# A change to a kernel

A Trainium2 kernel in raw Bass. Each change is traced through the code before it is run; then its result is given, and at the end why.

## The inputs

From the reference program:

~~~python
kernel_name = 'mk_prb_d1_jaxref_r4_a31bfd'
_drawn_inputs = setup_inputs
def setup_inputs(seed: int=0):
    np.random.seed(seed)
    _w = jnp.asarray
    def _L0_attn_setup():
        import jax, jax.numpy as jnp
        import numpy as np
        import math
        B, L, D_MODEL = (2, 512, 256)
        NUM_HEADS = 16
        FEATURE_DIM = 16
        HEAD_DIM = D_MODEL // NUM_HEADS
        EPS = 1e-12
        def taylor_exp(x):
            d = x.shape[-1]
            r2 = math.sqrt(2.0)
            rd = math.sqrt(d)
            rrd = math.sqrt(rd)
            x2 = (x[..., :, None] * x[..., None, :]).reshape(*x.shape[:-1], d * d) / r2
            ones = jnp.ones_like(x[..., :1])
            return jnp.concatenate([ones, x / rrd, x2 / rd], axis=-1)
        key = jax.random.key(seed)
        k0, k1, k2, k3, k4 = jax.random.split(key, 5)
        hidden_states = jax.random.normal(k0, (B, L, D_MODEL), dtype=jnp.float32)
        s = 1.0 / math.sqrt(D_MODEL)
        Wq = jax.random.normal(k1, (FEATURE_DIM * NUM_HEADS, D_MODEL), dtype=jnp.float32) * s
        Wk = jax.random.normal(k2, (FEATURE_DIM * NUM_HEADS, D_MODEL), dtype=jnp.float32) * s
        Wv = jax.random.normal(k3, (NUM_HEADS * HEAD_DIM, D_MODEL), dtype=jnp.float32) * s
        Wo = jax.random.normal(k4, (D_MODEL, NUM_HEADS * HEAD_DIM), dtype=jnp.float32) * s
        return {'hidden_states': hidden_states, 'Wq': Wq, 'Wk': Wk, 'Wv': Wv, 'Wo': Wo}
    _L0_attn_in = _L0_attn_setup()
    def _L0_ffn_setup():
        import jax, jax.numpy as jnp
        import numpy as np
        E = 8
        TOP_K = 2
        DIM = 256
        HID = 512
        key = jax.random.key(seed)
        k1, k2, k3, k4, k5 = jax.random.split(key, 5)
        s = 0.02
        x = jax.random.normal(k1, (2, 512, DIM), dtype=jnp.float32)
        Wg = jax.random.normal(k2, (DIM, E), dtype=jnp.float32) * s
        W1 = jax.random.normal(k3, (E, DIM, HID), dtype=jnp.float32) * s
        W2 = jax.random.normal(k4, (E, DIM, HID), dtype=jnp.float32) * s
        W3 = jax.random.normal(k5, (E, HID, DIM), dtype=jnp.float32) * s
        return {'x': x, 'Wg': Wg, 'W1': W1, 'W2': W2, 'W3': W3}
    _L0_ffn_in = _L0_ffn_setup()
    _d = {'L0_attn_hidden_states': _L0_attn_in['hidden_states'], 'L0_attn_Wq': _L0_attn_in['Wq'], 'L0_attn_Wk': _L0_attn_in['Wk'], 'L0_attn_Wv': _L0_attn_in['Wv'], 'L0_attn_Wo': _L0_attn_in['Wo'], 'L0_ffn_Wg': _L0_ffn_in['Wg'], 'L0_ffn_W1': _L0_ffn_in['W1'], 'L0_ffn_W2': _L0_ffn_in['W2'], 'L0_ffn_W3': _L0_ffn_in['W3']}
    _x0 = _d['L0_attn_hidden_states']
    _d['L0_attn_hidden_states'] = jax.random.normal(jax.random.fold_in(jax.random.key(seed), 1), (8, 512, 256), dtype=_x0.dtype)
    del _x0
    return _d
def setup_inputs(seed=0):
    import zlib
    import numpy as np
    out = dict(_drawn_inputs(seed))
    spreads = {}
    factors = {'L0_ffn_Wg': 3.884, 'L0_ffn_W1': 3.387, 'L0_ffn_W2': 3.356, 'L0_ffn_W3': 3.354}
    for name, (base, spread) in spreads.items():
        noise = np.random.default_rng([zlib.crc32(name.encode()), seed]).standard_normal(out[name].shape)
        drawn = base * np.exp(spread * noise) if base else spread * noise
        out[name] = jnp.asarray(drawn.astype(out[name].dtype))
    for name, factor in factors.items():
        out[name] = (out[name] * factor).astype(out[name].dtype)
    return out
~~~

## The kernel

This version passes the check below. Parts that the changes do not touch are left out, as marked.

~~~python
from contextlib import ExitStack
import concourse.bass as bass
from concourse import mybir
P = 128
NTOK = 4096
D = 256
NB = NTOK // P
NBATCH = 8
NE = 8
HID = 512
H = 16
NT = 2 * NB + NE - 1
NEG = -3.0e38
HA = 17
# ... lines 15 to 26 stand in the diff
I32 = mybir.dt.int32
U32 = mybir.dt.uint32
ALU = mybir.AluOpType
ACT = mybir.ActivationFunctionType
AX = mybir.AxisListType
PARTS = ((0, 0), (0, 1), (1, 0))
def slot_a(n):
    b, qd = divmod(n, 4)
    steps = [("v", 0, i) for i in range(4)] if n == 0 else []
    return steps + ([("C", b, 0)] if qd == 0 else [])
def slot_b(n):
    b, qd = divmod(n, 4)
    steps = [("T", b, 0)] if qd == 0 else []
    if n:
        steps.append(("t", (n - 1) // 4, (n - 1) % 4))
    if qd == 0:
        steps.append(("c", b, 2))
    elif qd == 1:
        steps.append(("c", b, 3))
        if b < LAST:
            steps += [("x", b + 1, 0), ("x", b + 1, 1)]
    elif qd == 2:
        if b < LAST:
            steps.append(("c", b + 1, 0))
    else:
# ... lines 52 to 90 stand in the diff
        def signals(*names):
            for n in names:
# ... lines 93 to 95 left out
        class Region:
            def __init__(self, lo, hi):
                self.at, self.hi = lo, hi
            def take(self, name, words, dt=F32, shape=None):
                lo, self.at = self.at, self.at + -(-words // 8) * 8
                assert self.at <= self.hi, (name, self.at, self.hi)
                n = words * 2 if dt == BF16 else words
                t = nc.alloc_sbuf_tensor_at(name, [P, n], dt, offset=org + 4 * lo)[:, :]
                if shape is None:
                    return t
                dims = "abcdef"[:len(shape)]
                return t.rearrange(f"p ({' '.join(dims)}) -> p {' '.join(dims)}", **dict(zip(dims, shape)))
        keep = Region(0, 440)
        ident = keep.take("ident", P)
        glist = keep.take("glist", 72, I32)
# ... lines 111 to 113 left out
        B0, D0, E0 = A0 + 8192, A0 + 16384, A0 + 32768
# ... lines 115 to 117 left out
        W12h = Region(D0, E0).take("w12h", 16384, F32R, (NE * 4, HID))
        W12l = Region(E0, room).take("w12l", 16384, F32R, (NE * 4, HID))
        W12r = Region(E0, room).take("w12r", 16384, F32, (NE * 4, HID))
# ... lines 121 to 160 left out
        ry = Region(E0 + 1024 * UNITS, E0 + 14336)
        xTh = ry.take("xTh", 1024, F32R, (2, 512))
        xTl = ry.take("xTl", 1024, F32R, (2, 512))
        Wqh = ry.take("Wqh", 1024, F32R, (2, 512))
# ... lines 165 to 207 stand in the diff
        ores = out[0:NTOK, :].rearrange("(b i p) c -> b p i c", i=4, p=P)
        signals("c_ones", "c_id", "c_z", "c_cs0", "c_below", "c_one", "c_onesb", "c_trib", "c_iota", "c_ids", "c_p",
                "c_km", "c_b4", "d_z", "d_wqk", "d_wv", "d_wo", *(f"d_xc{i}" for i in range(4)),
                *(f"d_x{i}" for i in range(4)), "d_xn0", "d_xn1", *(f"d_o{i}" for i in range(4)),
# ... lines 212 to 220 stand in the diff
            m, n = MISC[key]
            e.wait_ge(s[f"m{m}"], n)
        def release(i, *key):
            i.then_inc(s[f"m{MISC[key][0]}"], 1)
        def bank(*key):
            return banks[:, 5 + MISC[key][0], :]
        def bb(ap, n=NB):
            return ap.unsqueeze(2).to_broadcast([P, n, NE])
        def be(ap, n=NB):
            return ap.unsqueeze(1).to_broadcast([P, n, NE])
        def unit(n):
            return slice(2 * n, 2 * n + 2)
# ... lines 233 to 236 left out
        def out_sent(e, b):
            e.wait_ge(s[f"d_o{b % 4}"], 32 * (b // 4 + 1))
        def sync_program(e):
# ... lines 240 to 245 left out
            e.dma_start(out[NTOK:NTOK + P, :], zero[:, 0:D]).then_inc(s["d_z"], 16)
# ... lines 247 to 249 left out
            def store_out(b, h):
                done(e, "o", b, h)
                e.dma_start(ores[b][:, 2 * h:2 * h + 2, :], xa[b % 4][:, 2 * h:2 * h + 2, :]).then_inc(s[f"d_o{b % 4}"], 16)
            def load_w12(n):
                e.dma_start(W12r[:, unit(n), :], w12[:, unit(n), :]).then_inc(s[f"d_w{n}"], 16)
            def load_w3(n):
# ... lines 256 to 261 stand in the diff
                if 1 <= b < 6:
# ... lines 263 to 271 stand in the diff
                    store_xn(b + 2)
                if b:
                    store_out(b - 1, 1)
# ... lines 275 to 283 stand in the diff
            e.wait_ge(s["p_av"], NQ)
            for n in range(2, 7):
# ... lines 286 to 298 stand in the diff
            e.affine_select(out=ident[:], in_=ones[:], pattern=[[-1, P]], compare_op=ALU.is_equal, fill=0.0,
                            base=0, channel_multiplier=1).then_inc(s["c_id"], 1)
            e.iota(pidx[:, 0:1], pattern=[[0, 1]], base=0, channel_multiplier=1).then_inc(s["c_p"], 1)
# ... lines 302 to 307 left out
            e.memset(zero[:], 0.0).then_inc(s["c_z"], 1)
            e.memset(onesb[:], 1.0).then_inc(s["c_onesb"], 1)
            e.affine_select(out=trib[:], in_=ones[:], pattern=[[1, P]], compare_op=ALU.is_gt, fill=0.0,
                            base=0, channel_multiplier=-1).then_inc(s["c_trib"], 1)
            e.iota(iota_i[:], pattern=[[1, P]], base=0, channel_multiplier=0).then_inc(s["c_iota"], 1)
            e.iota(ids_i[:], pattern=[[P, NB]], base=-SPARE, channel_multiplier=1).then_inc(s["c_ids"], 1)
            def mask(n):
                for v, sq in ((T0[:, n % 2, :, 0:P], 2), (T1[:, :, 0:P], 4), (T1[:, :, 384:512], 4), (T2[:, :, 0:P], 5)):
# ... lines 316 to 336 stand in the diff
                    e.wait_ge(s["p_gt"], t - GR + 1)
                e.indirect_dma_start(xg[:, t % GR, :], None, xn_d,
                                     bass.IndirectOffsetOnAxis(glist[:, t:t + 1].bitcast(U32), 0)).then_inc(s[f"d_g{t % GR}"], 16)
            def scatter(t):
                e.wait_ge(s["v_yo"], t + 1)
                if t == 0:
                    for b in range(4, NBATCH):
                        out_sent(e, b)
                    e.wait_ge(s["d_z"], 32)
                else:
                    e.wait_ge(s["d_sc"], 16 * t)
# ... lines 348 to 357 stand in the diff
            e.wait_ge(s["d_cw"], 16)
            e.wait_ge(s["d_z"], 32)
# ... lines 360 to 369 stand in the diff
            e.dma_start(wqk_r[:], wqk).then_inc(s["d_wqk"], 16)
            e.dma_start(wv_r[:], wv).then_inc(s["d_wv"], 16)
# ... lines 372 to 392 left out
            def step(kind, b, k):
                if kind == "x":
                    e.wait_ge(s["p_x"], 2 * b + k + 1)
                    if b:
                        e.wait_ge(s["p_qk"], 4 * b)
                    e.activation(xTh[:, k, :], bank("x", b, k), ACT.Copy).then_inc(s["a_xh"], 1)
                elif kind == "c" and k % 2 == 0:
                    e.wait_ge(s["p_qk"], 4 * b + k + 1)
                    release(e.activation(Qs[:, k // 2, :], bank("c", b, k), ACT.Copy), "c", b, k)
                elif kind == "C":
                    e.wait_ge(s["p_c"], b + 1)
                    if b:
                        e.wait_ge(s["p_ct"], b)
                    else:
                        e.wait_ge(s["c_cs0"], 1)
                    release(e.activation(Cs[:, :, 0:HA], bank("C", b, 0)[:, 0:4 * HA].rearrange("p (r c) -> p r c", r=4),
                                         ACT.Copy), "C", b, 0)
                elif kind == "y":
                    e.wait_ge(s["p_y"], 2 * b + k + 1)
                    if b:
                        e.wait_ge(s["p_o"], 2 * b)
                    e.activation(yTh[:, k, :], bank("y", b, k), ACT.Copy).then_inc(s["a_yt"], 1)
            def w12_high(n):
                e.wait_ge(s[f"d_w{n}"], 16)
                e.activation(W12h[:, unit(n), :], W12r[:, unit(n), :], ACT.Copy).then_inc(s["a_wh"], 1)
            def w3_high(n):
                e.wait_ge(s[f"d_t{n}"], 16)
                e.activation(W3h[:, rows(n), :], W3r[:, rows(n), :], ACT.Copy).then_inc(s["a_th"], 1)
# ... lines 421 to 430 left out
            for n in range(NQ):
                b, qd = divmod(n, 4)
                squares0(n)
                for item in slot_a(n):
                    step(*item)
                if 1 <= b < 6 and qd in (1, 3) and 2 * b - 2 + qd // 2 < UNITS:
# ... lines 437 to 443 stand in the diff
                for item in slot_b(n):
                    step(*item)
                squares2(n)
                for item in slot_c(n):
# ... lines 448 to 451 left out
            e.wait_ge(s["v_nt"], 4 * NBATCH)
            e.activation(sm[:, 0, 0, :], sm[:, 0, 1, :], ACT.Silu).then_inc(s["a_warm"], 1)
            def expert_x(t):
                e.wait_ge(s["p_gt"], t + 1)
                if t:
                    e.wait_ge(s["p_g"], t)
                e.activation(xgh[:], banks[:, 4, 0:256].rearrange("p (k n) -> p k n", k=2), ACT.Copy).then_inc(s["a_gt"], 1)
# ... lines 459 to 464 left out
            e.wait_ge(s["p_o"], 2 * NBATCH)
            e.wait_ge(s["d_o2"], 64)
            e.wait_ge(s["a_warm"], 1)
            for t in range(NT + 1):
                if t >= 1:
                    high_s(t - 1)
                if t < NT:
                    e.wait_ge(s["p_h"], t + 1)
                    e.activation(hs[:], banks[:, 2 * (t % 2), :], ACT.Silu).then_inc(s["a_si"], 1)
                if t + 1 < NT:
                    expert_x(t + 1)
                if t + 1 < NE:
# ... lines 477 to 486 stand in the diff
                e.wait_ge(s[name], count[name])
            def stats(b):
# ... lines 489 to 499 left out
                e.tensor_scalar(sm[:, u, 0, :], mv[:, u, :, 1], 1e-5, None, ALU.add).then_inc(s["v_ve"], 1)
            def rsqrt(b):
# ... lines 502 to 505 left out
                e.scalar_tensor_tensor(sm[:, u, 3, :], sm[:, u, 0, :], 0.25, sm[:, u, 2, :], ALU.mult, ALU.mult).then_inc(s["v_nt"], 1)
                e.wait_ge(s["v_nt"], 4 * b + 2)
                e.tensor_tensor(sm[:, u, 3, :], sm[:, u, 3, :], sm[:, u, 1, :], ALU.add).then_inc(s["v_nt"], 1)
                e.wait_ge(s["v_nt"], 4 * b + 3)
                e.reciprocal(sm[:, u, 4, :], sm[:, u, 3, :]).then_inc(s["v_nt"], 1)
            def norm_x(b):
# ... lines 512 to 516 left out
                for t in range(4):
                    i = e.tensor_scalar(xb[:, u, t, :], xa[b % 4][:, t, :], mv[:, u, t, 0:1], sm[:, u, 4, t:t + 1],
                                        ALU.subtract, ALU.mult)
                i.then_inc(s["v_xn"], 1)
            def w_low(n, lo, raw, hi):
# ... lines 522 to 530 stand in the diff
                                ALU.subtract).then_inc(s["v_tl"], 1)
            def copy_yw(n):
# ... lines 533 to 536 left out
                e.tensor_tensor(yw[:, n % 2, :].rearrange("p (i m) -> p i m", i=4), banks[:, 4, :].rearrange("p (i m) -> p i m", i=4),
                                CT[:, n % 4, :].unsqueeze(2).to_broadcast([P, 4, P]), ALU.add).then_inc(s["v_yw"], 1)
            def normalise(b, qd):
# ... lines 540 to 543 left out
                e.tensor_scalar(rd[:, u], y4[:, :, :, 16], 2e-12, None, ALU.add).then_inc(s["v_rd"], 1)
# ... lines 545 to 547 left out
                if b:
                    e.wait_ge(s["p_y"], 2 * (b - 1) + qd // 2 + 1)
# ... lines 550 to 552 left out
            def step(kind, b, k):
                if kind == "x":
                    e.wait_ge(s["a_xh"], 2 * b + k + 1)
                    release(e.tensor_tensor(xTl[:, k, :], bank("x", b, k), xTh[:, k, :].bitcast(F32), ALU.subtract), "x", b, k)
                elif kind == "c" and k % 2:
                    e.wait_ge(s["p_qk"], 4 * b + k + 1)
                    if k == 1 and b:
                        e.wait_ge(s["p_s"], 5 * (4 * b - 2))
                    elif k == 3 and b:
                        e.wait_ge(s["p_s"], 5 * (4 * b))
                    e.wait_ge(s["c_km"], 1)
                    for h in range(2):
                        i = e.tensor_scalar(Ks[:, k // 2, h, :], bank("c", b, k), km[:, h:h + 1], None, ALU.mult)
                    release(i, "c", b, k)
                elif kind == "v":
                    e.wait_ge(s["p_v"], 4 * b + k + 1)
# ... lines 569 to 575 stand in the diff
                elif kind == "T":
                    e.wait_ge(s["p_ct"], b + 1)
                    if b:
                        e.wait_ge(s["v_yw"], 4 * b)
                    i = e.tensor_copy(CT[:], bank("T", b, 0)[:, 0:P].rearrange("p (q i) -> p q i", q=4)[:, :, 0:4])
# ... lines 581 to 586 stand in the diff
                elif kind == "o":
# ... lines 588 to 631 stand in the diff
                then(e.reciprocal(wts[:, 0, :], wts[:, 0, :]))
                then(e.tensor_tensor(wts[:, 1, :], wts[:, 1, :], wts[:, 0, :], ALU.mult))
                then(e.tensor_tensor(cw[:, 0], oh[:, 0], bb(wts[:, 0, :]), ALU.mult))
                then(e.tensor_tensor(cw[:, 1], oh[:, 1], bb(wts[:, 1, :]), ALU.mult))
                then(e.tensor_tensor(cw[:, 0], cw[:, 0], cw[:, 1], ALU.add), "v_cw")
            def experts():
                c72 = cmp[:].rearrange("p (t e) -> p t e", e=NE)
# ... lines 639 to 650 stand in the diff
            norm_x(0)
            e.wait_ge(s["c_p"], 1)
            then(e.tensor_scalar(pidx[:, 1:2], pidx[:, 0:1], 4, 1, ALU.logical_shift_right, ALU.bitwise_and))
            then(e.tensor_copy(km[:, 1:2], pidx[:, 1:2]))
            then(e.tensor_copy(pf[:], pidx[:, 0:1]))
            e.tensor_scalar(km[:, 0:1], km[:, 1:2], -1.0, 1.0, ALU.mult, ALU.add).then_inc(s["c_km"], 1)
            w_low(1, Wql, wqk_r, Wqh)
            w_low(2, Wvl, wv_r, Wvh)
            for item in FIRST:
                step(*item)
            stats(1)
            w_low(3, Wol, wo_r, Woh)
            rsqrt(1)
# ... lines 664 to 713 stand in the diff
                e.tensor_tensor(xgl[:], banks[:, 4, 0:256].rearrange("p (k n) -> p k n", k=2), xgh[:].bitcast(F32),
                                ALU.subtract).then_inc(s["v_gt"], 1)
            def low_s(t):
                e.wait_ge(s["a_st"], t + 1)
                e.tensor_tensor(sTl[:], banks[:, 5, :], sTh[:].bitcast(F32), ALU.subtract).then_inc(s["v_st"], 1)
            def weigh_y(t):
# ... lines 720 to 723 left out
                e.tensor_scalar(yo[:, t % 2, :], banks[:, 6 + t % 2, 0:256], xg[:, t % GR, bass.ds(expert + D, 1)], None,
                                ALU.mult).then_inc(s["v_yo"], 1)
            expert_x(0)
            e.wait_ge(s["v_te"], 1)
            for t in range(NT + 1):
                if t >= 1:
                    low_s(t - 1)
                if t < NT:
                    e.wait_ge(s["a_si"], t + 1)
                    e.wait_ge(s["p_g"], t + 1)
                    e.tensor_tensor(hs[:], banks[:, 2 * (t % 2) + 1, :], hs[:], ALU.mult).then_inc(s["v_mu"], 1)
                if t + 1 < NT:
# ... lines 736 to 741 stand in the diff
            def scores(n, part):
                b, qd = divmod(n, 4)
                g, h = divmod(qd, 2)
# ... lines 745 to 748 left out
                for j, (jm, c0, w, q0) in enumerate(jobs):
                    for r in range(4):
# ... lines 751 to 755 left out
                        rr = slice(32 * r, 32 * r + 32)
# ... lines 757 to 760 left out
            def attend(n):
                b, qd = divmod(n, 4)
# ... lines 763 to 769 left out
                for jm, w, v, mk in ((0, 512, T0[:, n % 2], 1), (1, 384, T1[:, :, 0:384], 2), (3, 128, T1[:, :, 384:512], 3),
                                     (2, 256, T2, 4)):
                    e.wait_ge(s["g_mk"], 4 * n + mk)
                    for r in range(4):
# ... lines 774 to 802 stand in the diff
                    e.wait_ge(s["v_xn"], b + 1)
                    e.wait_ge(s["c_id"], 1)
                    for t in range(4):
                        i = e.transpose(o[:, t * P:(t + 1) * P], xb[:, b % 2, t, k * P:(k + 1) * P], ident[:])
                    i.then_inc(s["p_x"], 1)
                elif kind == "c":
# ... lines 809 to 815 left out
                    i.then_inc(s["p_qk"], 1)
# ... lines 817 to 835 left out
                elif kind == "T":
                    done(e, "C", b, 0)
                    e.transpose(o[:, 0:P], Cs.rearrange("p r c -> p (r c)"), ident[:]).then_inc(s["p_ct"], 1)
# ... lines 839 to 850 left out
                elif kind == "o":
# ... lines 852 to 854 left out
                    for t in range(2):
                        for j in range(2):
                            for q, (ai, wi) in enumerate(PARTS):
                                i = e.matmul(o[:, t * D:(t + 1) * D], (yTh, yTl)[ai][:, j, (2 * k + t) * P:(2 * k + t + 1) * P],
# ... lines 859 to 865 stand in the diff
                    e.wait_ge(s[f"m{m}"], n - 1)
            for item in FIRST:
                step(*item)
# ... lines 869 to 883 left out
            def transpose_g(t):
                e.wait_ge(s[f"d_g{t % GR}"], 16 * (t // GR + 1))
                if t:
                    e.wait_ge(s["v_gt"], t)
                for k in range(2):
                    i = e.transpose(banks[:, 4, k * P:(k + 1) * P], xg[:, t % GR, k * P:(k + 1) * P], ident[:])
                i.then_inc(s["p_gt"], 1)
            expert = {}
            def up(t, m):
                e.wait_ge(s["v_gt"], t + 1)
# ... lines 894 to 899 left out
                i.then_inc(s["p_h" if m == 0 else "p_g"], 1)
# ... lines 901 to 919 left out
            e.wait_ge(s["v_te"], 1)
            e.wait_ge(s["v_yw"], NQ)
            e.wait_ge(s["a_s"], 5 * NQ)
# ... lines 923 to 925 left out
            for t in range(NT + 1):
# ... lines 927 to 935 stand in the diff
                if t < NT:
# ... lines 937 to 939 left out
                if 1 <= t <= NE:
                    e.wait_ge(s["v_tl"], t)
# ... lines 942 to 949 left out
def kernel(L0_attn_hidden_states, L0_attn_Wq, L0_attn_Wk, L0_attn_Wv, L0_attn_Wo,
# ... lines 951 to 972 left out
    args = [nc.dram_tensor(k, v.shape, mybir.dt.from_np(v.dtype), kind="ExternalInput").ap()
            for k, v in arrays.items()]
    args.append(nc.dram_tensor("out", (NTOK + P, D), F32, kind="ExternalOutput").ap())
# ... lines 976 to 978 left out
~~~

## The check

Each version is built for the chip and then run in the instruction-level simulator with its race detector on. The run must end, and the outputs must be finite and agree with the reference within bounds. A version can fail by a data race, a semaphore race, a deadlock, NaN or inf, wrong values, a read of memory that it has not written, or a refusal by the build. The simulator fills memory that was never written with NaN and refuses most reads of bytes that still belong to an earlier tile.

## Change 1, to the kernel above

~~~diff
--- before.py
+++ after.py
@@ -15,12 +15,12 @@
 GR = 4
 XW = D + NE
 VW = D + NE
-RING = 10
+ROWS = 272
 SPARE = NTOK
 LAST = NBATCH - 1
 NQ = 4 * NBATCH
-EARLY = 28
 UNITS = 9
+W12_BY_POOL = (12, 14)
 F32 = mybir.dt.float32
 BF16 = mybir.dt.bfloat16
 F32R = mybir.dt.float32r
@@ -52,39 +52,30 @@
         steps.append(("y", b, 0))
         if b < LAST:
             steps.append(("c", b + 1, 1))
-        else:
-            steps.append(("l", 10, 20))
     return steps
 def slot_c(n):
     b, qd = divmod(n, 4)
     if qd == 0:
-        steps = [("y", b - 1, 1)] if b else []
-        return steps + ([("r", 0, 0)] if b == LAST else [])
+        return ([("y", b - 1, 1)] if b else []) + [("r", b, 0)]
     if qd == 1:
         return [("o", b - 1, 0)] if b else []
     if qd == 2:
         steps = [("o", b - 1, 1)] if b else []
-        return steps + ([("v", b + 1, 0)] if b < LAST else [("l", 0, 10)])
-    return [("v", b + 1, i) for i in (1, 2, 3)] if b < LAST else [("l", 20, 30)]
+        return steps + ([("v", b + 1, 0)] if b < LAST else [])
+    return [("v", b + 1, i) for i in (1, 2, 3)] if b < LAST else [("G", 0, 0)]
 FIRST = (("x", 0, 0), ("x", 0, 1), ("c", 0, 0), ("c", 0, 1))
-END = (("l", 30, 40), ("t", LAST, 3), ("l", 40, 48), ("y", LAST, 1), ("l", 48, 56), ("o", LAST, 0), ("l", 56, 64),
-       ("o", LAST, 1))
+END = (("t", LAST, 3), ("y", LAST, 1), ("o", LAST, 0), ("o", LAST, 1))
 def misc_uses():
-    table, used, ring = {}, [0, 0, 0], [0, 1, 2]
+    table, used = {}, [0, 0, 0]
     steps = list(FIRST)
     for n in range(NQ):
         steps += slot_a(n) + slot_b(n) + slot_c(n)
-    for key in steps + list(END):
-        if key[0] == "l":
-            if key[1]:
-                continue
-            key = ("l",)
-        m = ring.pop(0)
-        used[m] += 1
-        table[key] = (m, used[m])
-        if key != ("l",):
-            ring.append(m)
+    for i, key in enumerate(steps + list(END)):
+        used[i % 3] += 1
+        table[key] = (i % 3, used[i % 3])
     return table, used
+def pool_units(n):
+    return sum(1 for u in W12_BY_POOL if u < n)
 def build(nc, x, wqk, wv, wo, w12, w3, out):
     with ExitStack() as ctx:
         s = {}
@@ -165,43 +156,45 @@
         Wql = ry.take("Wql", 1024, F32R, (2, 512))
         Wvh = ry.take("Wvh", 2 * VW, F32R, (2, VW))
         rr = Region(D0 + 14336, E0)
-        L = rr.take("L", 256, F32, (NB, NE))
-        eq = rr.take("eq", 256, F32, (NB, NE))
         oh = rr.take("oh", 512, F32, (2, NB, NE))
-        Mb = rr.take("Mb", 128, BF16)
-        rk = rr.take("rk", 33 * NE, F32, (NB + 1, NE))
+        cw = rr.take("cw", 512, F32, (2, NB, NE))
         cmp = rr.take("cmp", 72 * NE)
-        rl = Region(D0 + 14336, E0)
-        ohb = rl.take("ohb", RING * P, F32R, (RING, P))
-        ohi = rl.take("ohi", RING * 72, F32R, (RING, 72))
+        tf = rr.take("tf", 72)
+        lists = rr.take("lists", P)
         rw = Region(E0 + 14336, room)
         ones = rw.take("ones", P)
         iota = rw.take("iota", P)
         iota_i = rw.take("iota_i", P, I32)
+        spare = rw.take("spare", P)
         trib = rw.take("trib", P // 2, BF16)
         onesb = rw.take("onesb", P // 2, BF16)
         ids_i = rw.take("ids_i", 32, I32)
         ids = rw.take("ids", 32)
         pidx = rw.take("pidx", 2, I32)
         pf = rw.take("pf", 1)
+        L = rw.take("L", 32, F32, (4, NE))
+        eq = rw.take("eq", 32, F32, (4, NE))
+        ix = rw.take("ix", 4)
+        Mb = rw.take("Mb", 16, BF16)
+        rk = rw.take("rk", 32, F32, (4, NE))
+        taken = rw.take("taken", NE)
         i8m = rw.take("i8m", NE)
+        i4096 = rw.take("i4096", NE)
         i128 = rw.take("i128", 32)
         ge8 = rw.take("ge8", 64, F32, (NE, NE))
         tl = rw.take("tl", NE)
         end = rw.take("end", NE)
-        base = rw.take("base", NE)
+        of = rw.take("of", 4)
+        row = rw.take("row", 1, I32)
         m12 = rw.take("m12", 64, F32, (2, NB))
-        ix = rw.take("ix", 32)
-        sf = rw.take("sf", 64, F32, (2, NB))
-        si = rw.take("si", 64, I32, (2, NB))
+        sf = rw.take("sf", 8, F32, (2, 4))
         slots = rw.take("slots", 64, I32, (2, NB))
-        abf = rw.take("abf", 128, F32, (2, 2, NB))
-        tf = rw.take("tf", 72)
         wts = rw.take("wts", 64, F32, (2, NB))
-        cw = rw.take("cw", 512, F32, (2, NB, NE))
         zero = rw.take("zero", XW)
         i8 = iota[:, 0:NE]
         xn_d = nc.dram_tensor("xn_scr", (NTOK + P, XW), F32, kind="Internal").ap()
+        table = nc.dram_tensor("lists_scr", (ROWS * P, 1), F32, kind="Internal").ap()
+        table_rows = table.rearrange("(r q) o -> r (q o)", q=P)
         xin = x.rearrange("(b i p) c -> b p i c", i=4, p=P)
         xno = xn_d[0:NTOK, 0:D].rearrange("(b i p) c -> b p i c", i=4, p=P)
         cwo = xn_d[0:NTOK, D:XW].rearrange("(n p) c -> p n c", p=P)
@@ -212,9 +205,9 @@
                 "d_cw", *(f"d_w{i}" for i in range(16)), *(f"d_t{i}" for i in range(NE)),
                 "v_bn", "v_ag", "v_ve", "a_sq", "v_nt", "v_xn", "p_x", "a_xh", "a_wa", "v_wa", "p_qk", "p_v",
                 "p_s", "a_s", "g_mk", "p_av", "v_yw", "p_c", "p_ct", "p_t", "v_rd", "v_yn", "p_y", "a_yt", "p_o",
-                "m0", "m1", "m2", "a_wh", "v_wl", "g_wl", "a_th", "v_tl",
-                "v_rt", "v_M", "p_rk", "v_d", "a_ex", "a_warm", "v_slots", "v_ab", "v_te", "v_cw", "v_ohb", "g_ohi",
-                "p_gl", *(f"d_g{i}" for i in range(GR)), "p_gt", "a_gt", "v_gt", "p_h", "p_g",
+                "m0", "m1", "m2", "a_wh", "v_wh", "v_wl", "g_wl", "a_th", "v_tl",
+                "v_rt", "v_M", "p_rk", "v_d", "a_ex", "a_warm", "v_slots", "v_te", "v_cw", "v_row", "v_spare", "d_tab",
+                "d_sl", "d_li", "p_gl", "v_gl", *(f"d_g{i}" for i in range(GR)), "p_gt", "a_gt", "v_gt", "p_h", "p_g",
                 "a_si", "v_mu", "p_st", "a_st", "v_st", "p_yo", "v_yo", "d_sc")
         MISC, USED = misc_uses()
         def done(e, *key):
@@ -256,6 +249,9 @@
                 e.dma_start(W3r[:, rows(n), :], w3[:, rows(n), :]).then_inc(s[f"d_t{n}"], 16)
             store_xn(0)
             store_xn(1)
+            e.wait_ge(s["v_spare"], 1)
+            for r in (0, P, ROWS - P):
+                e.dma_start(table_rows[r:r + P, :], spare[:]).then_inc(s["d_tab"], 16)
             for b in range(NBATCH):
                 if b == 1:
                     e.wait_ge(s["v_wa"], 3)
@@ -263,9 +259,6 @@
                     for n in (2 * b - 2, 2 * b - 1):
                         if n < UNITS:
                             load_w12(n)
-                if b == LAST:
-                    e.wait_ge(s["v_cw"], 1)
-                    e.dma_start(cwo, cw[:, 0]).then_inc(s["d_cw"], 16)
                 if b:
                     store_out(b - 1, 0)
                 if b + 2 < NBATCH:
@@ -275,9 +268,12 @@
                     if b + 3 < NBATCH:
                         out_sent(e, b - 1)
                         e.dma_start(xa[(b + 3) % 4][:], xin[b + 3]).then_inc(s[f"d_x{(b + 3) % 4}"], 16)
-            e.wait_ge(s["p_qk"], 4 * NBATCH)
-            for n in range(UNITS, 14):
-                load_w12(n)
+                if b == LAST:
+                    e.wait_ge(s["p_qk"], 4 * NBATCH)
+                    for n in range(UNITS, 14):
+                        load_w12(n)
+            e.wait_ge(s["v_cw"], 1)
+            e.dma_start(cwo, cw[:, 0]).then_inc(s["d_cw"], 16)
             e.wait_ge(s["p_av"], NQ - 1)
             load_w3(0)
             load_w3(1)
@@ -286,13 +282,14 @@
                 load_w3(n)
             e.wait_ge(s["p_t"], NQ)
             load_w3(7)
-            store_out(LAST, 0)
-            store_out(LAST, 1)
-            done(e, "l")
+            e.wait_ge(s["v_gl"], 1)
+            e.wait_ge(s["v_te"], 1)
             e.wait_ge(s["d_cw"], 16)
             e.wait_ge(s["d_z"], 32)
             load_w12(14)
             load_w12(15)
+            store_out(LAST, 0)
+            store_out(LAST, 1)
         def gpsimd_program(e):
             e.memset(ones[:], 1.0).then_inc(s["c_ones"], 1)
             e.wait_ge(s["c_ones"], 1)
@@ -316,21 +313,26 @@
                     e.wait_ge(s["a_s"], 5 * n + sq)
                     e.affine_select(out=v, in_=v, pattern=[[0, 4], [1, P]], compare_op=ALU.is_ge, fill=-1.0, base=0,
                                     channel_multiplier=-1).then_inc(s["g_mk"], 1)
-            def tile_of(i0, i1):
-                e.wait_ge(s["v_ab"], 1)
-                e.wait_ge(s["v_te"], 1)
+            def place(b, i0, i1):
+                e.wait_ge(s["v_slots"], b + 1)
+                e.wait_ge(s["d_tab"], 48)
                 for i in range(i0, i1):
-                    blk, k = divmod(i, 2)
-                    if i >= RING:
-                        e.wait_ge(s["p_gl"], i - RING + 1)
-                    e.tensor_scalar(ohi[:, i % RING, :], iota[:, 0:72], abf[:, 0, k, blk:blk + 1], ids[:, blk:blk + 1],
-                                    ALU.is_equal, ALU.mult).then_inc(s["g_ohi"], 1)
+                    k, blk = i // 4, 4 * b + i % 4
+                    e.indirect_dma_start(table, bass.IndirectOffsetOnAxis(slots[:, k, blk:blk + 1].bitcast(U32), 0),
+                                         ids[:, blk:blk + 1], None).then_inc(s["d_sl"], 16)
             for n in range(NQ):
+                b, qd = divmod(n, 4)
                 mask(n)
-                if n == NQ - 2:
-                    tile_of(0, 20)
-                elif n == NQ - 1:
-                    tile_of(20, 2 * NB)
+                if b < LAST:
+                    if qd < 3:
+                        place(b, 3 * qd, min(3 * qd + 3, 8))
+                elif qd < 2:
+                    place(b, 4 * qd, 4 * qd + 4)
+                elif qd == 2:
+                    e.wait_ge(s["v_row"], 1)
+                    e.wait_ge(s["d_sl"], 16 * 2 * NB)
+                    e.indirect_dma_start(lists[:], None, table_rows,
+                                         bass.IndirectOffsetOnAxis(row[:, 0:1].bitcast(U32), 0)).then_inc(s["d_li"], 16)
             def gather(t):
                 if t >= GR:
                     e.wait_ge(s["v_yo"], t - GR + 1)
@@ -348,10 +350,10 @@
                 e.indirect_dma_start(out, bass.IndirectOffsetOnAxis(glist[:, t:t + 1].bitcast(U32), 0), yo[:, t % 2, :], None,
                                      compute_op=ALU.add).then_inc(s["d_sc"], 16)
             def w12_low(n):
-                e.wait_ge(s["a_wh"], n + 1)
+                e.wait_ge(s["a_wh"], n - 1)
                 e.tensor_tensor(W12l[:, unit(n), :], W12r[:, unit(n), :], W12h[:, unit(n), :].bitcast(F32),
                                 ALU.subtract).then_inc(s["g_wl"], 1)
-            done(e, "l")
+            e.wait_ge(s["v_gl"], 1)
             e.wait_ge(s["p_s"], 5 * NQ)
             e.wait_ge(s["d_xn0"], 64)
             e.wait_ge(s["d_xn1"], 64)
@@ -360,10 +362,10 @@
             for t in range(GR):
                 gather(t)
             for t in range(NT):
-                if UNITS + t < 16:
-                    w12_low(UNITS + t)
                 if t + GR < NT:
                     gather(t + GR)
+                if UNITS + 2 + t in W12_BY_POOL:
+                    w12_low(UNITS + 2 + t)
                 scatter(t)
             e.wait_ge(s["d_sc"], 16 * NT)
         def scalar_program(e):
@@ -437,7 +439,7 @@
                     w12_high(2 * b - 2 + qd // 2)
                 if b < NBATCH - 2 and qd == 1:
                     root(b + 2)
-                if n == NQ - 4:
+                if n == NQ - 3:
                     e.wait_ge(s["v_d"], 1)
                     e.activation(wts[:, 1, :], wts[:, 1, :], ACT.Exp).then_inc(s["a_ex"], 1)
                 squares1(n)
@@ -477,10 +479,10 @@
                     if t + 1 == 6:
                         out_sent(e, LAST)
                     w3_high(t + 1)
-                if UNITS + t < 16:
-                    w12_high(UNITS + t)
+                if UNITS + 2 + t < 16:
+                    w12_high(UNITS + 2 + t)
         def vector_program(e):
-            count = {"v_rt": 0, "v_M": 0, "v_d": 0, "v_slots": 0, "v_ab": 0, "v_te": 0, "v_cw": 0}
+            count = {"v_rt": 0, "v_M": 0, "v_d": 0, "v_slots": 0, "v_te": 0, "v_cw": 0, "v_row": 0, "v_spare": 0, "v_wh": 0}
             def then(instruction, name="v_rt"):
                 count[name] += 1
                 instruction.then_inc(s[name], 1)
@@ -522,9 +524,17 @@
                 e.wait_ge(s["a_wa"], n)
                 e.tensor_tensor(lo[:], raw[:], hi[:].bitcast(F32), ALU.subtract).then_inc(s["v_wa"], 1)
             def w12_low(n):
-                e.wait_ge(s["a_wh"], n + 1)
+                if n < UNITS:
+                    e.wait_ge(s["a_wh"], n + 1)
+                elif n >= UNITS + 2:
+                    e.wait_ge(s["a_wh"], n - 1)
                 e.tensor_tensor(W12l[:, unit(n), :], W12r[:, unit(n), :], W12h[:, unit(n), :].bitcast(F32),
                                 ALU.subtract).then_inc(s["v_wl"], 1)
+            def w12_both(n):
+                e.wait_ge(s[f"d_w{n}"], 16)
+                out_sent(e, n - 5)
+                then(e.tensor_copy(W12h[:, unit(n), :], W12r[:, unit(n), :]), "v_wh")
+                w12_low(n)
             def w3_low(n):
                 e.wait_ge(s["a_th"], n + 1)
                 e.tensor_tensor(W3l[:, rows(n), :], W3r[:, rows(n), :], W3h[:, rows(n), :].bitcast(F32),
@@ -569,7 +579,7 @@
                     e.wait_ge(s["c_one"], 1)
                     if b >= 2:
                         e.wait_ge(s["p_av"], 4 * (b - 1))
-                    e.tensor_copy(L[:, 4 * b + k, :], bank("v", b, k)[:, D:VW]).then_inc(s["v_rt"], 1)
+                    e.tensor_copy(L[:, k, :], bank("v", b, k)[:, D:VW]).then_inc(s["v_rt"], 1)
                     count["v_rt"] += 1
                     i = e.tensor_copy(vau[:, b % 2, k, :, 0:16], bank("v", b, k)[:, 0:D].rearrange("p (h c) -> p h c", c=16))
                     release(i, "v", b, k)
@@ -581,6 +591,13 @@
                     release(i, "T", b, 0)
                 elif kind == "t":
                     normalise(b, k)
+                elif kind == "r":
+                    places(b)
+                elif kind == "G":
+                    e.wait_ge(s["p_gl"], 1)
+                    release(e.tensor_copy(glist[:], bank("G", 0, 0)[:, 0:72]), "G", 0, 0)
+                    done(e, "G", 0, 0)
+                    e.nop().then_inc(s["v_gl"], 1)
                 elif kind == "y":
                     e.wait_ge(s["a_yt"], 2 * b + k + 1)
                     release(e.tensor_tensor(yTl[:, k, :], bank("y", b, k), yTh[:, k, :].bitcast(F32), ALU.subtract), "y", b, k)
@@ -588,44 +605,52 @@
                     e.wait_ge(s["p_o"], 2 * b + k + 1)
                     xr = xa[b % 4][:, 2 * k:2 * k + 2, :]
                     release(e.tensor_tensor(xr, bank("o", b, k).rearrange("p (i c) -> p i c", i=2), xr, ALU.add), "o", b, k)
-            def top(b0, b1, k):
-                n = b1 - b0
-                l, q = L[:, b0:b1], eq[:, b0:b1]
+            def top_two(b):
+                blks = slice(4 * b, 4 * b + 4)
                 e.wait_ge(s["v_rt"], count["v_rt"])
-                then(e.tensor_reduce(m12[:, k, b0:b1], l, AX.X, ALU.max))
-                then(e.tensor_tensor(q, l, bb(m12[:, k, b0:b1], n), ALU.is_equal))
-                then(e.tensor_tensor(q, q, be(i8m[:], n), ALU.mult))
-                then(e.tensor_reduce(ix[:, b0:b1], q, AX.X, ALU.min))
-                then(e.tensor_tensor(oh[:, k, b0:b1], be(i8m[:], n), bb(ix[:, b0:b1], n), ALU.is_equal))
-                if k == 0:
-                    then(e.scalar_tensor_tensor(l, oh[:, 0, b0:b1], NEG, l, ALU.mult, ALU.add))
-                else:
-                    then(e.tensor_tensor(Mb[:, b0 * NE:b1 * NE].rearrange("p (b e) -> p b e", e=NE),
-                                         oh[:, 0, b0:b1], oh[:, 1, b0:b1], ALU.add), "v_M")
+                for k in range(2):
+                    then(e.tensor_reduce(m12[:, k, blks], L[:], AX.X, ALU.max))
+                    then(e.tensor_tensor(eq[:], L[:], bb(m12[:, k, blks], 4), ALU.is_equal))
+                    then(e.tensor_tensor(eq[:], eq[:], be(i8m[:], 4), ALU.mult))
+                    then(e.tensor_reduce(ix[:], eq[:], AX.X, ALU.min))
+                    then(e.tensor_tensor(oh[:, k, blks], be(i8m[:], 4), bb(ix[:], 4), ALU.is_equal))
+                    if k == 0:
+                        then(e.scalar_tensor_tensor(L[:], oh[:, 0, blks], NEG, L[:], ALU.mult, ALU.add))
+                if b:
+                    e.wait_ge(s["p_rk"], b)
+                then(e.tensor_tensor(Mb[:].rearrange("p (b e) -> p b e", e=NE), oh[:, 0, blks], oh[:, 1, blks], ALU.add), "v_M")
+                if b == LAST:
+                    then(e.tensor_tensor(wts[:, 1, :], m12[:, 1, :], m12[:, 0, :], ALU.subtract), "v_d")
+            def places(b):
+                blks = slice(4 * b, 4 * b + 4)
+                o = bank("r", b, 0)
+                e.wait_ge(s["p_rk"], b + 1)
+                then(e.tensor_tensor(rk[:], o[:, 0:4 * NE].rearrange("p (b e) -> p b e", e=NE), be(taken[:], 4), ALU.add))
+                release(e.tensor_tensor(taken[:], o[:, 4 * NE:5 * NE], taken[:], ALU.add), "r", b, 0)
+                for k in range(2):
+                    then(e.tensor_tensor(eq[:], oh[:, k, blks], rk[:], ALU.mult))
+                    then(e.tensor_reduce(sf[:, k, :], eq[:], AX.X, ALU.add))
+                then(e.tensor_copy(slots[:, :, blks], sf[:]), "v_slots")
+                done(e, "r", b, 0)
             def tiles():
-                e.wait_ge(s["p_rk"], 1)
-                i = e.tensor_copy(rk[:], bank("r", 0, 0)[:, 0:33 * NE].rearrange("p (b e) -> p b e", e=NE))
-                release(i, "r", 0, 0)
-                done(e, "r", 0, 0)
                 c32 = cmp[:, 0:256].rearrange("p (e i) -> p e i", e=NE)
-                then(e.tensor_tensor(c32, rk[:, NB, :].unsqueeze(2).to_broadcast([P, NE, 32]),
+                then(e.tensor_tensor(taken[:], taken[:], i4096[:], ALU.subtract))
+                then(e.tensor_tensor(c32, taken[:].unsqueeze(2).to_broadcast([P, NE, 32]),
                                      i128[:].unsqueeze(1).to_broadcast([P, NE, 32]), ALU.is_gt))
                 then(e.tensor_reduce(tl[:], c32, AX.X, ALU.add))
                 then(e.tensor_scalar(tl[:], tl[:], 1.0, None, ALU.max))
                 then(e.tensor_tensor(ge8[:], ge8[:], be(tl[:], NE), ALU.mult))
                 then(e.tensor_reduce(end[:], ge8[:], AX.X, ALU.add))
-                then(e.tensor_tensor(base[:], end[:], tl[:], ALU.subtract))
-                then(e.tensor_scalar(base[:], base[:], 128.0, None, ALU.mult))
-                then(e.tensor_tensor(rk[:, 0:NB, :], rk[:, 0:NB, :], be(base[:]), ALU.add))
-            def places():
-                for k in range(2):
-                    then(e.tensor_tensor(eq[:], oh[:, k], rk[:, 0:NB, :], ALU.mult))
-                    then(e.tensor_reduce(sf[:, k, :], eq[:], AX.X, ALU.add))
-                then(e.tensor_copy(slots[:], sf[:]), "v_slots")
-                then(e.tensor_scalar(si[:], slots[:], 7, None, ALU.logical_shift_right))
-                then(e.tensor_copy(abf[:, 0], si[:]))
-                then(e.tensor_scalar(si[:], slots[:], 127, None, ALU.bitwise_and))
-                then(e.tensor_copy(abf[:, 1], si[:]), "v_ab")
+                then(e.tensor_tensor(tl[:], end[:], tl[:], ALU.subtract))
+                then(e.tensor_scalar(rk[:, 0, :], end[:], pf[:, 0:1], None, ALU.is_le))
+                then(e.tensor_reduce(of[:, 0:1], rk[:, 0, :], AX.X, ALU.add))
+                then(e.tensor_scalar(of[:, 0:1], of[:, 0:1], 7.0, None, ALU.min))
+                then(e.tensor_scalar(rk[:, 1, :], i8, of[:, 0:1], None, ALU.is_equal))
+                then(e.tensor_tensor(rk[:, 1, :], rk[:, 1, :], tl[:], ALU.mult))
+                then(e.tensor_reduce(of[:, 1:2], rk[:, 1, :], AX.X, ALU.add))
+                then(e.tensor_scalar(of[:, 2:3], of[:, 0:1], 32.0, pf[:, 0:1], ALU.mult, ALU.add))
+                then(e.tensor_tensor(of[:, 2:3], of[:, 2:3], of[:, 1:2], ALU.subtract))
+                then(e.tensor_scalar(row[:], of[:, 2:3], ROWS - 1.0, None, ALU.min), "v_row")
             def weights():
                 e.wait_ge(s["a_ex"], 1)
                 then(e.tensor_scalar(wts[:, 0, :], wts[:, 1, :], 1.0, None, ALU.add))
@@ -639,12 +664,6 @@
                 then(e.tensor_tensor(c72, iota[:, 0:72].unsqueeze(2).to_broadcast([P, 72, NE]), be(end[:], 72), ALU.is_ge))
                 then(e.tensor_reduce(tf[:], c72, AX.X, ALU.add))
                 then(e.tensor_scalar(texp[:], tf[:], 7.0, None, ALU.min), "v_te")
-            def place_of(i0, i1):
-                for i in range(i0, i1):
-                    blk, k = divmod(i, 2)
-                    if i >= RING:
-                        e.wait_ge(s["p_gl"], i - RING + 1)
-                    e.tensor_scalar(ohb[:, i % RING, :], iota[:], abf[:, 1, k, blk:blk + 1], None, ALU.is_equal).then_inc(s["v_ohb"], 1)
             e.memset(banks[:, 4, :], 0.0).then_inc(s["c_b4"], 1)
             stats(0)
             rsqrt(0)
@@ -664,50 +683,42 @@
             norm_x(1)
             e.wait_ge(s["c_iota"], 1)
             then(e.tensor_copy(iota[:], iota_i[:]))
+            then(e.tensor_scalar(spare[:], iota[:], float(SPARE), None, ALU.add), "v_spare")
             e.wait_ge(s["c_ids"], 1)
             then(e.tensor_copy(ids[:], ids_i[:]))
             then(e.tensor_scalar(i8m[:], i8, -8.0, None, ALU.add))
             then(e.tensor_scalar(i128[:], iota[:, 0:32], 128.0, None, ALU.mult))
+            then(e.tensor_scalar(i4096[:], i8, 4096.0, None, ALU.mult))
+            then(e.tensor_scalar(taken[:], i8, 4096.0, None, ALU.mult))
             then(e.tensor_tensor(ge8[:], bb(i8, NE), be(i8, NE), ALU.is_ge))
             for n in range(NQ):
                 b, qd = divmod(n, 4)
+                if n and qd == 0:
+                    top_two(b)
                 if n:
                     copy_yw(n - 1)
-                for item in slot_a(n) + slot_b(n) + slot_c(n):
+                for item in slot_a(n):
+                    step(*item)
+                if n == 0:
+                    top_two(0)
+                for item in slot_b(n) + slot_c(n):
                     step(*item)
                 if b < NBATCH - 2:
                     (stats, rsqrt, norm_x, lambda _: None)[qd](b + 2)
                 if 1 <= b < 6 and qd in (1, 3) and 2 * b - 2 + qd // 2 < UNITS:
                     w12_low(2 * b - 2 + qd // 2)
-                if b == LAST - 1:
-                    if qd < 2:
-                        top(0, EARLY, qd)
-                    elif qd == 3:
-                        top(EARLY, NB, 0)
-                        top(EARLY, NB, 1)
-                        then(e.tensor_tensor(wts[:, 1, :], m12[:, 1, :], m12[:, 0, :], ALU.subtract), "v_d")
                 if b == LAST:
                     if qd == 0:
                         tiles()
-                        places()
                     elif qd == 1:
+                        experts()
                         weights()
-                        experts()
-                    elif qd == 2:
-                        place_of(0, 20)
-                    else:
-                        place_of(20, 40)
+                    elif qd == 3:
+                        w12_both(UNITS)
             copy_yw(NQ - 1)
-            place_of(40, 48)
-            step("t", LAST, 3)
-            place_of(48, 56)
-            step("y", LAST, 1)
-            place_of(56, 64)
-            e.wait_ge(s["p_gl"], 2 * NB)
-            then(e.tensor_scalar(tf[:], bank("l")[:, 0:72], 0.0, pf[:, 0:1], ALU.is_equal, ALU.mult))
-            release(e.scalar_tensor_tensor(glist[:], bank("l")[:, 0:72], float(SPARE), tf[:], ALU.add, ALU.add), "l")
-            step("o", LAST, 0)
-            step("o", LAST, 1)
+            for item in END:
+                step(*item)
+            w12_both(UNITS + 1)
             w3_low(0)
             def expert_x(t):
                 e.wait_ge(s["a_gt"], t + 1)
@@ -736,6 +747,8 @@
                     expert_x(t + 1)
                 if t + 1 < NE:
                     w3_low(t + 1)
+                if UNITS + 2 + t < 16 and UNITS + 2 + t not in W12_BY_POOL:
+                    w12_low(UNITS + 2 + t)
                 if t >= 1:
                     weigh_y(t - 1)
         def tensor_program(e):
@@ -774,29 +787,7 @@
                         i = e.matmul(banks[32 * r:32 * r + HA, 4, 512 - w:512], vau[:, b % 2, jm, 4 * qd + r, :], v[:, r, :],
                                      start=(jm == 0), stop=(jm == 2), skip_group_check=True)
                 i.then_inc(s["p_av"], 1)
-            def lists(i0, i1):
-                for i in range(i0, i1):
-                    e.wait_ge(s["v_ohb"], i + 1)
-                    e.wait_ge(s["g_ohi"], i + 1)
-                    e.matmul(bank("l")[:, 0:72], ohb[:, i % RING, :], ohi[:, i % RING, :], start=(i == 0),
-                             stop=(i == 2 * NB - 1), skip_group_check=True).then_inc(s["p_gl"], 1)
-            def ranks():
-                o = bank("r", 0, 0)
-                for b0, b1 in ((0, EARLY), (EARLY, NB)):
-                    e.wait_ge(s["v_M"], 1 if b0 == 0 else 2)
-                    e.matmul(o[:, b0 * NE:b1 * NE], trib[:], Mb[:, b0 * NE:b1 * NE], start=(b0 == 0), stop=False,
-                             skip_group_check=True)
-                    for b in range(b0, b1):
-                        i = e.matmul(o[:, (b + 1) * NE:(NB + 1) * NE].rearrange("p (b e) -> p b e", e=NE), onesb[:],
-                                     Mb[:, b * NE:(b + 1) * NE].unsqueeze(1).to_broadcast([P, NB - b, NE]),
-                                     start=False, stop=(b == NB - 1), skip_group_check=True)
-                i.then_inc(s["p_rk"], 1)
             def step(kind, b, k):
-                if kind == "l":
-                    if b == 0:
-                        free(("l",))
-                    lists(b, k)
-                    return
                 free((kind, b, k))
                 o = bank(kind, b, k)
                 if kind == "x":
@@ -859,7 +850,16 @@
                                              (Woh, Wol)[wi][:, j, :], start=(j == 0 and q == 0), stop=(j == 1 and q == 2))
                     i.then_inc(s["p_o"], 1)
                 elif kind == "r":
-                    ranks()
+                    e.wait_ge(s["v_M"], b + 1)
+                    e.matmul(o[:, 0:4 * NE], trib[:], Mb[:], start=True, stop=False, skip_group_check=True)
+                    for j in range(4):
+                        i = e.matmul(o[:, (j + 1) * NE:5 * NE].rearrange("p (b e) -> p b e", e=NE), onesb[:],
+                                     Mb[:, j * NE:(j + 1) * NE].unsqueeze(1).to_broadcast([P, 4 - j, NE]),
+                                     start=False, stop=(j == 3), skip_group_check=True)
+                    i.then_inc(s["p_rk"], 1)
+                elif kind == "G":
+                    e.wait_ge(s["d_li"], 16)
+                    e.transpose(o[:, 0:P], lists[:], ident[:]).then_inc(s["p_gl"], 1)
             def free(key):
                 m, n = MISC[key]
                 if n > 1:
@@ -927,9 +927,9 @@
                 if t < NT:
                     expert[t] = e.value_load(texp[0:1, t:t + 1], min_val=0, max_val=NE - 1)
                     if t < NE:
-                        e.wait_ge(s["v_wl"], min(2 * t + 2, UNITS))
-                        if 2 * t + 2 > UNITS:
-                            e.wait_ge(s["g_wl"], 2 * t + 2 - UNITS)
+                        e.wait_ge(s["v_wl"], 2 * t + 2 - pool_units(2 * t + 2))
+                        if pool_units(2 * t + 2):
+                            e.wait_ge(s["g_wl"], pool_units(2 * t + 2))
                     up(t, 0)
                 if t >= 1:
                     transpose_s(t - 1)
~~~

### Trace

1. The diff, hunk by hunk.
 - Constants: `ROWS = 272`, `W12_BY_POOL = (12, 14)`; `RING` and `EARLY` go.
 - Slots: "l" steps go, "r" comes once per batch, "G" once at n = 31; `misc_uses` becomes a plain mod-3 rotation of banks 5 to 7.
 - Regions: `rr` loses its ring buffers and gains `cw`, `tf`, `lists`; `rw` gains `spare`, `L`, `taken`, `of`, `row` and others; DRAM `table` is new.
 - Semaphores: `v_wh`, `v_row`, `v_spare`, `d_tab`, `d_sl`, `d_li`, `v_gl`.
 - Sync: three `d_tab` stores; `cwo`, w12 loads and the last stores move.
 - GpSimd: `tile_of` becomes `place` scatters and one `lists` gather; `w12_low` takes units 12 and 14.
 - Scalar: Exp one trip later, units 11 to 15 high.
 - Vector: `top_two`, `places`, `tiles`, `w12_both`, "G". Tensor: per-batch "r", "G" transpose, new `v_wl`/`g_wl` counts.

2. Space. `rr` spans D0+14336 to E0, which is 2048 words; 512+512+576+72+128 = 1800. `rw` starts at E0+14336 and `W12l` needs 16384 words from E0, so at least 2048 words exist; its takes sum to 1456. Both fit.

3. Rotation of the misc banks. PE takes `free(key)` in step order and waits for the previous user's release. "r" is released by the `taken` update, "G" by the `glist` copy; each key has one release. Vector calls `top_two(b)` at the head of n = 4b, before PE's "r" in slot_c; at n = 0 it follows the four "v" steps. `top_two(b)` waits `p_rk` ≥ b, which "r" of batch b−1 gave. No cycle.

4. `top_two` on four rows of `L`. Does "v" of the next batch overwrite `L` early? "v"(b+1, 0) comes at n = 4b+2 on the same engine, and every `then` waits for its own instruction. The four `v_rt` increments of the copies are counted and waited for by `e.wait_ge(s["v_rt"], count["v_rt"])`. Closed.

5. Ranks. The `trib` matmul with `start=True` writes columns 0:32 and clears the bank's bits; the j = 0 `onesb` matmul covers 8:40, so 32:40 is overwritten and 8:32 accumulates. j = 3 covers 32:40 only. The Trainium skill's PSUM page states add where the bit is set and overwrite where it is clear. `taken` starts at 4096·e and grows by the totals. A slot is 4096·e plus rank, at most 32767, below 272·128 = 34816.

6. Initial fill of the table. `for r in (0, P, ROWS - P)` gives rows 0:128, 128:256 and 144:272. Rows 144:256 are written by two DMAs with no wait between. Is that ordered? The skill's DMA page says that two DMAs on one queue are not ordered by it. Both carry the same `spare` tile, whose partitions are all alike (`iota_i` has `channel_multiplier=0`), so the bytes agree whichever lands last; whether the check treats one queue's DMAs as ordered is not printed. A possible data race, not a value fault. The scatters wait `d_tab` ≥ 48, the full count.

7. Scatter `place`. Batches 0 to 6 place 3+3+2 = 8; batch 7 places 4+4. That is 64 DMAs, and `e.wait_ge(s["d_sl"], 16 * 2 * NB)` is 1024 = 64·16. Destinations are distinct slots. The data is `ids[:, blk:blk + 1]`. `ids` is a float copy of `ids_i`.

8. What is in `ids_i`? The printed, unaltered line is `e.iota(ids_i[:], pattern=[[P, NB]], base=-SPARE, channel_multiplier=1)`. With SPARE = 4096, block 0 partition 0 holds −4096; block 16 partition 0 holds −2048; block 31 partition 127 holds 3968+127−4096 = −1. No hunk covers that line, and the vector copy `then(e.tensor_copy(ids[:], ids_i[:]))` is context. So the table receives token − 4096.

9. Does a later line add the 4096 back? The removed code did: `glist` was the bank value plus `float(SPARE)` plus a `tf` term that gave unfilled places a spare row. The new path is gather into `lists`, then `e.transpose(o[:, 0:P], lists[:], ident[:])`, then `e.tensor_copy(glist[:], bank("G", 0, 0)[:, 0:72])`. No add appears. The spare entries are `iota + SPARE`, already absolute rows 4096 to 4223, so the new table is meant to hold absolute rows; only the real tokens are off by 4096.

10. Consequence. `tiles` gives row p the value 32·e + p − start(e). For p = 0, end[0] ≥ 1, so e = 0 and row 0, which holds expert 0's first tokens. `glist[:, 0]` thus holds values such as −4096 (as int32). `gather(0)` uses `glist[:, t:t + 1].bitcast(U32)`, so −4096 reads as 4294963200, against `xn_d` of 4224 rows. The access lies outside the tensor; no bounds argument is given. Were it read as signed, it would still be before row 0. Certain on every schedule, as every token's entry is negative.

11. The w12 counts. Vector does units 0 to 8, 9, 10, then 11, 13, 15; pool does 12 and 14. Scalar's highs are 0 to 8, then 11 on, so unit 11 is the tenth and `a_wh` ≥ n − 1 = 10 is right. PE at t = 6 wants `v_wl` 13 and `g_wl` 1; at t = 7, 14 and 2. Matched. `w12_both` waits `v_wh` inside `then` before `w12_low`. The occupants of W12h units 9 to 12 are in omitted lines.

12. Reuse of `rw` and `rr` by units 14 and 15. Sync waits `v_gl`, `v_te`, `d_cw` and `d_z` before `load_w12(14)`. `v_gl` follows `p_gl`, `d_li`, `v_row` and all `d_sl`, so `slots`, `ids`, `row` and `lists` are finished. The moved `store_out(LAST)` comes after those loads, none of which needs it. Closed.

13. Weighing. The overlapping fill of rows 144:256 is met first in time but writes equal bytes from one queue, and its status is open. The missing offset is certain: negative token ids reach an unsigned row index in `gather(0)`. Forecast: the first expert gather goes out of bounds of `xn_d`.

Verdict before the run: it reads memory that it has not written, or goes out of bounds (chance of passing: 4 in 100).

### Result

The version failed with a data race.

~~~text
RaceCondition: Single-core race (core 0)
WRITE(lists_scr) without proper synchronization with prior op WRITE(lists_scr) that updates d_tab to 32, but this WRITE only waited on d_tab >= 0. Both are SDMA packets (numbered per (queue, engine) ring, over the whole run, in the order their producers registered them): prior is packets on HWDGE queue of SP (qSPDynamicHW) engines 0,1,2,3,4,5,6,7,8,9,10,11,12,13,14,15 (#12 on engine 0); current is packets on HWDGE queue of SP (qSPDynamicHW) engines 0,1,2,3,4,5,6,7,8,9,10,11,12,13,14,15 (#13 on engine 0): the two DMAs spray these bytes over their engines differently (or the simulator does not k [cut]
Prior Instruction I-152 :  SP DMACopy out=[dt.float32@lists_scr_set+16384:[[128, 128], [1, 128]]] in=[dt.float32@spare_107_set:[[128, 128], [1, 128]]] queue=qSPDynamicHW mode=Copy oob_is_err=True cce_op=AluOpType.bypass single_packet=False ant_dge_precooked=True  update:S[d_tab]+=16
Current Instruction I-153 :  SP DMACopy out=[dt.float32@lists_scr_set+18432:[[128, 128], [1, 128]]] in=[dt.float32@spare_107_set:[[128, 128], [1, 128]]] queue=qSPDynamicHW mode=Copy oob_is_err=True cce_op=AluOpType.bypass single_packet=False ant_dge_precooked=True  update:S[d_tab]+=16
Prior Instruction Traceback:
  File
~~~

## Trying a fix

Step 6 found it: I-152 at offset 16384 is row 128 and takes `d_tab` to 32; I-153 at 18432 is row 144, with no wait. The third store needs only rows 256:272. The edits also mend steps 8 and 9: `ids_i` must start at 0.

~~~diff
--- before.py
+++ after.py
@@ -251,6 +251,6 @@
             store_xn(1)
             e.wait_ge(s["v_spare"], 1)
-            for r in (0, P, ROWS - P):
-                e.dma_start(table_rows[r:r + P, :], spare[:]).then_inc(s["d_tab"], 16)
+            for r, n in ((0, P), (P, P), (2 * P, ROWS - 2 * P)):
+                e.dma_start(table_rows[r:r + n, :], spare[0:n, :]).then_inc(s["d_tab"], 16)
             for b in range(NBATCH):
                 if b == 1:
@@ -308,5 +308,5 @@
                             base=0, channel_multiplier=-1).then_inc(s["c_trib"], 1)
             e.iota(iota_i[:], pattern=[[1, P]], base=0, channel_multiplier=0).then_inc(s["c_iota"], 1)
-            e.iota(ids_i[:], pattern=[[P, NB]], base=-SPARE, channel_multiplier=1).then_inc(s["c_ids"], 1)
+            e.iota(ids_i[:], pattern=[[P, NB]], base=0, channel_multiplier=1).then_inc(s["c_ids"], 1)
             def mask(n):
                 for v, sq in ((T0[:, n % 2, :, 0:P], 2), (T1[:, :, 0:P], 4), (T1[:, :, 384:512], 4), (T2[:, :, 0:P], 5)):
~~~

The stores now cover 128, 128 and 16 disjoint rows, 272 in all, and three increments still make 48. Real entries become 0 to 4095, beside spare rows 4096 to 4223, so every gather index lies inside `xn_d`. No space or semaphore changes. The remaining risk is another fault behind the race, most of all in the reuse of W12h units 9 to 12, whose occupants rest on left-out lines. A pass is likelier than not. Chance of passing: 73 in 100.

The patched version passed the check.

The run confirms that the two edits together pass the check; it was not made on a chip. The smaller third store cures the race by removing the overlap, and gives up no overlap of work and no part of the change. The id edit was not tested alone. "`ids_i` must start at 0" is too strict: adding `SPARE` in the copy to `ids` would do as well.

## Why change 1 failed

The rule that decides is in the Trainium skill's DMA page: a shared queue does not order two DMAs' writes, nothing orders them across the 16 engines, and only the completion semaphore does. Row 144 is partition 16 of `spare` in one store and partition 0 in the other, so different engines can carry it. Before the change there was no DRAM table and no fill.

On a chip the overlap itself is harmless by the code: both stores take row-independent values if every partition of `iota` is alike (`channel_multiplier=0`), so either order leaves the same bytes, and scatters wait for `d_tab` 48.

The second edit removes a separate fault, ids still offset by `-SPARE`, which would harm a chip too (not run).

The trace in hindsight. Step 6 found the overlap and even cited the page's rule, then left it open: "whether the check treats one queue's DMAs as ordered is not printed". It was decidable: the page says one queue does not order DMAs, and the check lists data races without exempting equal bytes. Step 13 then left its status open, although the stores precede any gather on every schedule, and ranked the offset ids first. The forecast should have been a data race.

Steps 8 to 10 are sound about the code, and the patched version sets `base=0`. That fault lies later and was not reached in the failing run, so its out-of-bounds form is not run.

Step 3 omits that PE's "r" waits `v_M`; the conclusion is unaffected.

To carry over. When a tail chunk is moved back to keep a full-size store, as with `ROWS - P`, check it for overlap with the previous store: two unwaited DMAs to the same bytes are a race for this check, even from one queue and with equal data.
